# A change to a kernel

A Trainium2 kernel in raw Bass. Each change is traced through the code before it is run; then its result is given, and at the end why.

## The inputs

The reference program's inputs, by name, type and shape:

~~~text
x: float32 [64, 128, 128]
ctx_2048: float32 [64, 77, 256]
mask_BxS2_ik0: int32 [64, 77]
mask_BxS2_if0: int32 [64, 77]
L0_xattn_b: float32 [1]
L0_ffn_k0: bool [256, 512]
L0_ffn_k1: bool [512, 512]
L0_ffn_k2: bool [512, 128]
L0_ffn_s0: float32 []
L0_ffn_s1: float32 []
L0_ffn_s2: float32 []
L1_xattn_W_in: float32 [128, 128]
L1_xattn_b_in: float32 [128]
L1_xattn_g_res: float32 [128]
L1_xattn_g_init: float32 [256]
L1_ffn_W: float32 [8, 128, 128]
L1_ffn_b: float32 [8, 128]
L1_ffn_Wg: float32 [8, 128]
L1_ffn_bg: float32 [8]
~~~

## The kernel

This version passes the check below. Parts that the changes do not touch are left out, as marked.

~~~python
from contextlib import ExitStack
import math
import numpy as np
import concourse.bass as bass
from concourse import mybir
ALU = mybir.AluOpType
ACT = mybir.ActivationFunctionType
F32 = mybir.dt.float32
F16 = mybir.dt.float16
BF16 = mybir.dt.bfloat16
I32 = mybir.dt.int32
U8 = mybir.dt.uint8
# ... lines 13 to 21 left out
class Group:
    def __init__(self, base, i):
        self.n = i * 2 + base
        self.half = i + base // 2
        self.p = base % 2
        self.static = isinstance(i, int)
    def has(self, back):
        return not self.static or self.n >= back
class Signal:
    def __init__(self, sem, per=1):
        self.sem, self.per = sem, per
    def of(self, g, k=None, back=0):
        return g.n * self.per + ((self.per if k is None else k) - back * self.per)
def build(nc, x, ctx, mask, lens, b_attn, k0, k1, k2, s0, s1, s2, w_in, b_in, g_res, g_init, w_moe, b_moe, w_gate, b_gate, out):
    B, S, D = x.shape
    NK, DC = ctx.shape[1], ctx.shape[2]
    F = k0.shape[1]
    FC = F // D
    E = w_moe.shape[0]
    G = 4
    NG = B // G
    HD = D // HEADS
    HR = 32 // HD
    R = HEADS // HR
    W = G * D
    assert S == 128 and D == 128 and W == 512 and NG % 2 == 0 and NG >= 6
    es = ExitStack()
    with es:
        def sb(name, shape, dt=F32):
            return es.enter_context(nc.sbuf_tensor(name, shape, dt))
        def signal(name, per=1):
            return Signal(es.enter_context(nc.semaphore(name)), per)
        ident = sb("ident", [128, 128])
# ... lines 55 to 91 left out
        w_moeT = sb("w_moeT", [D, E * D])
        w_gateT = sb("w_gateT", [D, E])
# ... lines 94 to 96 left out
        bin_b = sb("bin_b", [NK, D])
        battn = sb("battn", [128, 1])
        xa = sb("xa", [128, 2, W])
        cx = sb("cx", [NK, 2, G, DC])
# ... lines 101 to 106 left out
        xn = [sb(f"xn{i}", [128, W]) for i in range(4)]
        qT = sb("qT", [128, W])
        kT = sb("kT", [128, HR, G, NK])
# ... lines 110 to 112 left out
        prT = sb("prT", [NK, G, HEADS, S])
        rden = sb("rden", [128, G, HEADS])
        att = sb("att", [128, W])
# ... lines 116 to 119 left out
        hp0 = sb("hp0", [NK, G, D])
        hp = sb("hp", [NK, G, D])
        endc = sb("endc", [NK, G])
        at_end = sb("at_end", [NK, G, S], BF16)
        bm = sb("bm", [S, G], BF16)
        pick = sb("pick", [NK, 2, G, S])
        dep = sb("dep", [NK, 2, G, D])
        xb = sb("xb", [128, 2, W])
        zT = sb("zT", [128, 2, W], F16)
        h1 = sb("h1", [128, 2, FC, W], F16)
        h2 = sb("h2", [128, 2, FC, W], F16)
# ... lines 131 to 137 stand in the diff
        ge = sb("ge", [128, G, E])
        gs = sb("gs", [128, G])
        gr = sb("gr", [128, G])
        gp = sb("gp", [128, G, E])
        top = sb("top", [128, G, 8])
        topi = sb("topi", [128, G, 8], U32)
# ... lines 144 to 153 stand in the diff
        pc = es.enter_context(nc.psum_tensor("pc", [128, 2, 512], F32))
        loaded = [signal(f"loaded{p}", 48) for p in range(2)]
        stored = [signal(f"stored{p}", 16) for p in range(2)]
        weights_in = signal("weights_in").sem
# ... lines 158 to 162 left out
        a_stats = signal("a_stats")
        a_ve = signal("a_ve")
        a_rstd = signal("a_rstd")
# ... lines 166 to 168 left out
        a_xT = signal("a_xT")
        a_cT = signal("a_cT")
        a_qT = signal("a_qT")
        a_kT = signal("a_kT")
# ... lines 173 to 177 left out
        a_prT = signal("a_prT", 2)
# ... lines 179 to 181 left out
        a_att = signal("a_att")
        a_x1 = signal("a_x1")
# ... lines 184 to 210 left out
        c_yT = signal("c_yT", 2)
        c_proj = signal("c_proj")
        c_x3 = signal("c_x3")
        c_gate = signal("c_gate")
        c_gl = signal("c_gl")
# ... lines 216 to 226 left out
        c_wgt = signal("c_wgt")
        c_wT = signal("c_wT")
        c_wTs = signal("c_wTs")
        c_bias = signal("c_bias")
        c_acc0 = signal("c_acc0")
# ... lines 232 to 248 stand in the diff
        @block.sync
        def _(sp):
            loads = [
                (lens_i[:], lens), (k0_u[:], k0.rearrange("(a p) f -> p a f", p=128)),
# ... lines 253 to 256 left out
                (nat[:, 0:E, :], w_moe.rearrange("e o d -> o e d")), (nat[:, E, :], w_in),
                (nat[0:E, E + 1, :], w_gate), (gres[:], g_res.rearrange("(d a) -> d a", a=1)),
                (bmoe[:], b_moe), (bgate[:], bcast(b_gate, 128)),
                (gpatch[:], bcast(g_init[0:D], NK)), (bin_b[:], bcast(b_in, NK)),
            ]
            assert len(loads) == WEIGHT_LOADS
            def load(g):
                if g.has(2):
                    sp.wait_ge(a_x1.sem, a_x1.of(g, back=2))
                    sp.wait_ge(a_vx.sem, a_vx.of(g, back=2))
                    sp.wait_ge(a_hp0.sem, a_hp0.of(g, back=2))
                    sp.wait_ge(a_mask.sem, a_mask.of(g, back=2))
                sp.dma_start(xa[:, g.p, :].rearrange("s (j d) -> s j d", j=G),
                             x[bass.ds(g.n * G, G)].rearrange("j s d -> s j d")).then_inc(loaded[g.p].sem, 16)
                sp.dma_start(cx[:, g.p], ctx[bass.ds(g.n * G, G)].rearrange("j k d -> k j d")).then_inc(loaded[g.p].sem, 16)
                sp.dma_start(mask_i[:, g.p, :],
                             mask[bass.ds(g.n * G, G)].rearrange("j k -> (j k)").partition_broadcast(128)
                             ).then_inc(loaded[g.p].sem, 16)
            def store(g):
                sp.wait_ge(c_out.sem, c_out.of(g))
                sp.dma_start(out[bass.ds(g.n * G, G)].rearrange("j s d -> s j d"),
                             xo[:, g.p, :].rearrange("s (j d) -> s j d", j=G)).then_inc(stored[g.p].sem, 16)
# ... lines 279 to 293 stand in the diff
        @block.gpsimd
        def _(pool):
            nc.gpsimd.memset(ident[:], 0.0)
            nc.gpsimd.memset(tri[:], 1.0)
# ... lines 298 to 304 left out
            nc.gpsimd.iota(step_i[:], [[1, S]], base=0, channel_multiplier=0)
            nc.gpsimd.iota(rank_i[:], [[0, 1]], base=1, channel_multiplier=1)
            nc.gpsimd.iota(lag_i[:], [[1, NK]], base=0, channel_multiplier=-1)
            nc.gpsimd.iota(expert_i[:], [[1, E]], base=0, channel_multiplier=0)
            nc.gpsimd.iota(row_i[:], [[0, 2]], base=0, channel_multiplier=1).then_inc(made_pool, 1)
            pool.wait_ge(made_pool, 1)
            nc.gpsimd.affine_select(out=ident[:], in_=ident[:], compare_op=ALU.not_equal, fill=1.0, base=0,
                                    pattern=[[-1, 128]], channel_multiplier=1)
            nc.gpsimd.affine_select(out=tri[:], in_=tri[:], compare_op=ALU.is_ge, fill=0.0, base=0,
                                    pattern=[[1, S]], channel_multiplier=-1)
# ... lines 315 to 321 left out
            def rstd(n, g, stats, k, ve_sig, out_sig, k_eps=0):
                pool.wait_ge(stats.sem, stats.of(g, k))
                nc.gpsimd.tensor_tensor(ve[n][:], mv[n][:, :, 1], eps[:, :, k_eps], ALU.add).then_inc(ve_sig.sem, 1)
                pool.wait_ge(ve_sig.sem, ve_sig.of(g, k))
                nc.gpsimd.tensor_tensor(rs[n][:], ve[n][:], neg_half[:], ALU.pow).then_inc(out_sig.sem, 1)
            def patches(g):
                pool.wait_ge(loaded[g.p].sem, 48 * g.half + 48)
                if g.has(2):
                    pool.wait_ge(a_pv.sem, a_pv.of(g, back=2))
                nc.gpsimd.tensor_tensor(spare_pool[:, 0:1], spare_pool[:, 1:2], spare_pool[:, 2:3], ALU.add)
                nc.gpsimd.tensor_copy(vx[:, g.p, :, :, 0:HD],
                                      cx[:, g.p, :, D:2 * D].rearrange("k j (h d) -> k j h d", h=HEADS)
                                      ).then_inc(a_vx.sem, 1)
                pool.wait_ge(a_ss.sem, a_ss.of(g))
                nc.gpsimd.tensor_tensor(ssm[:], ss[:], eps[0:NK, :, 2], ALU.add).then_inc(a_ssm.sem, 1)
# ... lines 337 to 339 left out
                nc.gpsimd.tensor_tensor(hp0[:], cx[:, g.p, :, 0:D], rk[:].unsqueeze(2).to_broadcast([NK, G, D]),
                                        ALU.mult).then_inc(a_hp0.sem, 1)
                pool.wait_ge(a_hp0.sem, a_hp0.of(g))
                if g.has(1):
                    pool.wait_ge(a_scan.sem, a_scan.of(g, back=1))
                nc.gpsimd.tensor_tensor(hp[:], hp0[:], gpatch[:].unsqueeze(1).to_broadcast([NK, G, D]),
                                        ALU.mult).then_inc(a_hp.sem, 1)
            def boundaries(g):
                pool.wait_ge(a_endc.sem, a_endc.of(g))
                if g.has(1):
                    pool.wait_ge(a_cnt.sem, a_cnt.of(g, back=1))
                nc.gpsimd.tensor_tensor(spare_pool[:, 0:1], spare_pool[:, 1:2], spare_pool[:, 2:3], ALU.add)
# ... lines 352 to 375 stand in the diff
            dve.wait_ge(made_pool, 3)
            nc.vector.tensor_copy(step[:], step_i[:])
            nc.vector.tensor_copy(rank[:], rank_i[:])
# ... lines 379 to 385 left out
            nc.vector.tensor_scalar(head_scale[:, 0:1], row_f[:, 0:1], -qs / HD, qs, ALU.mult, ALU.add)
# ... lines 387 to 392 left out
            nc.vector.tensor_tensor_scan(ends[:], lens_f[:], zero_b[:], -1.0, ALU.add, ALU.add)
            nc.vector.tensor_scalar(s_sgn[:, 3:5], s_sgn[:, 0:2], 2.0, -1.0, ALU.mult, ALU.add).then_inc(made_dve, 1)
            dve.wait_ge(made_dve, 4)
            nc.vector.tensor_scalar(wrap[:], ends[:], 0.0, float(S), ALU.is_lt, ALU.mult)
# ... lines 397 to 401 left out
            nc.vector.tensor_tensor(ends[:], ends[:], wrap[:], ALU.add)
            nc.vector.scalar_tensor_tensor(s_sgn[:, 2:3], s_sgn[:, 0:1], s_sgn[:, 1:2], s_raw[:, 2:3], ALU.mult, ALU.mult)
            nc.vector.tensor_scalar(w1[:], k0_d[:], s_sgn[:, 7:8], None, ALU.mult)
            nc.vector.tensor_scalar(w2[:], k1_u[:], s_sgn[:, 5:6], s_sgn[:, 6:7], ALU.mult, ALU.add)
            nc.vector.tensor_scalar(w3[:], k2_u[:], 2.0, -1.0, ALU.mult, ALU.add).then_inc(made_dve, 1)
# ... lines 407 to 409 left out
            nc.vector.tensor_copy(w_moeT[:, 0:512], pa[:, 0, :])
            nc.vector.tensor_copy(w_moeT[:, 512:1024], pa[:, 1, :])
            nc.vector.tensor_scalar(w_inT[:], pa[:, 2, 0:D], gres[:, 0:1], (1 + RMS_EPS) ** -0.5, ALU.mult, ALU.mult)
            nc.vector.tensor_copy(w_gateT[:], pa[:, 2, D:D + E])
            nc.vector.tensor_copy(endsT[:], pa[0:NK, 3, 0:B]).then_inc(made_dve, 1)
            dve.wait_ge(made_dve, 8)
            def stats(n, src, g, k, bn, sig):
                for j in range(G):
                    last = nc.vector.bn_stats(st[n][:, j, :], src[:, j * D:(j + 1) * D])
# ... lines 419 to 424 left out
            def normalise(n, src, g, k, rstd, sig):
                dve.wait_ge(rstd.sem, rstd.of(g, k))
                for j in range(G):
                    last = nc.vector.tensor_scalar(xn[n][:, j * D:(j + 1) * D], src[:, j * D:(j + 1) * D],
                                                   mv[n][:, j, 0:1], rs[n][:, j:j + 1], ALU.subtract, ALU.mult)
                last.then_inc(sig.sem, 1)
# ... lines 431 to 439 stand in the diff
            def a_normalise(g):
                if g.has(1):
                    dve.wait_ge(a_xT.sem, a_xT.of(g, back=1))
                normalise(0, xa[:, g.p, :], g, 1, a_rstd, a_xn)
            def a_softmax(g, q):
                scores = pa[:, :, 0:2 * HR * NK].rearrange("p r (j e k) -> p r j e k", j=2, e=HR)
                dve.wait_ge(a_score.sem, a_score.of(g, q + 1))
                for j in range(2):
                    last = nc.vector.tensor_reduce(mx[:, q, j, :].rearrange("p (r e) -> p r e", r=R), scores[:, :, j], X, ALU.max)
                last.then_inc(a_max.sem, 1)
                dve.wait_ge(a_max.sem, a_max.of(g, q + 1))
                if g.has(1):
                    dve.wait_ge(a_turn.sem, a_turn.of(g, q + 1, back=1))
                for j in range(2):
                    last = nc.vector.tensor_tensor(
                        pr[:, q, :, j], scores[:, :, j],
                        mx[:, q, j, :].rearrange("p (r e) -> p r e", r=R).unsqueeze(3).to_broadcast([128, R, HR, NK]),
                        ALU.subtract)
                last.then_inc(a_sub.sem, 1)
            def a_boundary(g):
                dve.wait_ge(a_cnt.sem, a_cnt.of(g))
                nc.vector.tensor_scalar(bm[:], pa[:, 3, 0:G], 1.0, None, ALU.min).then_inc(a_bm.sem, 1)
            def a_depool(g):
                dve.wait_ge(a_scan.sem, a_scan.of(g))
                if g.has(2):
                    dve.wait_ge(c_proj.sem, c_proj.of(g, back=2))
                nc.vector.tensor_tensor(dep[:, g.p], pa[0:NK, 2, :].rearrange("k (j d) -> k j d", j=G),
                                        bin_b[:].unsqueeze(1).to_broadcast([NK, G, D]), ALU.add).then_inc(a_dep.sem, 1)
                dve.wait_ge(a_cum.sem, a_cum.of(g))
                nc.vector.tensor_scalar(pick[:, g.p], pa[0:NK, 3, :].rearrange("k (j s) -> k j s", j=G), 1.0, rank[:, 0:1],
                                        ALU.max, ALU.is_equal).then_inc(a_pick.sem, 1)
            def a_end(g):
                dve.wait_ge(a_pv.sem, a_pv.of(g))
                po = pa[:, 0:2, 0:2 * HEADS * (HD + 1)].rearrange("p b (j h c) -> p b j h c", j=2, h=HEADS)
# ... lines 474 to 481 left out
                last.then_inc(a_att.sem, 1)
                dve.wait_ge(a_att.sem, a_att.of(g))
                nc.vector.tensor_tensor(xb[:, g.p, :], att[:], xa[:, g.p, :], ALU.add).then_inc(a_x1.sem, 1)
            def b_start(g):
                dve.wait_ge(a_x1.sem, a_x1.of(g))
                stats(1, xb[:, g.p, :], g, 1, b_bn, b_stats)
            def b_normalise(g):
                if g.has(1):
                    dve.wait_ge(b_psum.sem, b_psum.of(g, 1, back=1))
                normalise(1, xb[:, g.p, :], g, 1, b_rstd, b_xn)
            def b_low(g, k):
                dve.wait_ge(b_hi.sem, b_hi.of(g, k + 1))
                src = pb[:, k % 2, :]
                if k == 0:
                    last = nc.vector.tensor_tensor(zT[:, 1, :], src, zT[:, 0, :], ALU.subtract)
                else:
                    h = h1 if k <= FC else h2
                    last = nc.vector.scalar_tensor_tensor(h[:, 1, (k - 1) % FC, :], src, 0.0, h[:, 0, (k - 1) % FC, :],
                                                          ALU.max, ALU.subtract)
                last.then_inc(b_lo.sem, 1)
            def b_end(g):
                k = 2 * FC + 1
                dve.wait_ge(b_psum.sem, b_psum.of(g, k + 1))
                nc.vector.scalar_tensor_tensor(xc[:, g.p, :], pb[:, k % 2, :], s_sgn[:, 2:3], xb[:, g.p, :],
                                               ALU.mult, ALU.add).then_inc(b_x2.sem, 1)
# ... lines 507 to 509 left out
            def c_normalise(g, k):
                if g.has(1):
                    dve.wait_ge(c_turn.sem, c_turn.of(g, k, back=1))
                normalise(1 + k, xc[:, g.p, :] if k == 1 else xd[:], g, k, c_rstd, c_xn)
            def c_mid(g):
                dve.wait_ge(c_proj.sem, c_proj.of(g))
                nc.vector.tensor_tensor(xd[:], pc[:, 1, :], xc[:, g.p, :], ALU.add).then_inc(c_x3.sem, 1)
                dve.wait_ge(c_x3.sem, c_x3.of(g))
                stats(3, xd[:], g, 2, c_bn, c_stats)
            def c_gates(g):
                dve.wait_ge(c_gate.sem, c_gate.of(g))
                nc.vector.tensor_tensor(gl[:], pc[:, 1, 0:G * E].rearrange("p (j e) -> p j e", j=G),
                                        bgate[:].unsqueeze(1).to_broadcast([128, G, E]), ALU.add).then_inc(c_gl.sem, 1)
                dve.wait_ge(c_gl.sem, c_gl.of(g))
                nc.vector.tensor_reduce(gm[:], gl[:], X, ALU.max).then_inc(c_gm.sem, 1)
                dve.wait_ge(c_gm.sem, c_gm.of(g))
                nc.vector.tensor_tensor(gd[:], gl[:], gm[:].unsqueeze(2).to_broadcast([128, G, E]),
                                        ALU.subtract).then_inc(c_gd.sem, 1)
            def c_gates2(g):
                dve.wait_ge(c_ge.sem, c_ge.of(g))
                nc.vector.tensor_reduce(gs[:], ge[:], X, ALU.add).then_inc(c_gs.sem, 1)
# ... lines 531 to 533 left out
                nc.vector.tensor_tensor(gp[:], ge[:], gr[:].unsqueeze(2).to_broadcast([128, G, E]),
# ... lines 535 to 548 left out
                for t in range(2):
                    last = nc.vector.tensor_tensor(hit[:, t], expert[:].unsqueeze(1).to_broadcast([128, G, E]),
                                                   topf[:, :, t:t + 1].to_broadcast([128, G, E]), ALU.is_equal)
                last.then_inc(c_hit.sem, 1)
                dve.wait_ge(c_hit.sem, c_hit.of(g))
                for t in range(2):
# ... lines 555 to 574 stand in the diff
                        last = nc.vector.tensor_scalar(acc[:, cols], src, w, None, ALU.mult)
# ... lines 576 to 643 stand in the diff
        @block.scalar
        def _(act):
            act.wait_ge(made_pool, 3)
            nc.scalar.activation(decayT[:], lag2[:], ACT.Exp, scale=-float(DT)).then_inc(made_act, 1)
            act.wait_ge(made_dve, 8)
            def a_turned(g):
# ... lines 650 to 659 stand in the diff
                act.wait_ge(loaded[g.p].sem, 48 * g.half + 48)
                if g.has(1):
                    act.wait_ge(a_ssm.sem, a_ssm.of(g, back=1))
                for j in range(G):
                    last = nc.scalar.activation(sq[:, j, :], cx[:, g.p, j, :], ACT.Square, accum_out=ss[:, j:j + 1])
                last.then_inc(a_ss.sem, 1)
            def a_exponent(g, q):
                act.wait_ge(a_sub.sem, a_sub.of(g, q + 1))
                flat = pr[:, q].rearrange("p r j e k -> p (r j e k)")
                nc.scalar.activation(flat, flat, ACT.Exp).then_inc(a_exp.sem, 1)
            def a_turned_back(g, q):
                act.wait_ge(a_turn.sem, a_turn.of(g, q + 1))
                if g.has(1):
                    act.wait_ge(a_pv.sem, a_pv.of(g, back=1))
                for j in range(2):
                    last = nc.scalar.activation(prT[:, 2 * q + j].rearrange("k (b h) s -> k b (h s)", b=2),
                                                pa[0:NK, 2 * j:2 * j + 2, :], ACT.Copy)
                last.then_inc(a_prT.sem, 1)
            def b_high(g, k):
                act.wait_ge(b_psum.sem, b_psum.of(g, k + 1))
                src = pb[:, k % 2, :]
                if k == 0:
                    if g.has(1):
                        act.wait_ge(b_psum.sem, b_psum.of(g, 1 + FC, back=1))
                    last = nc.scalar.activation(zT[:, 0, :], src, ACT.Copy)
                else:
                    h = h1 if k <= FC else h2
                    last = nc.scalar.activation(h[:, 0, (k - 1) % FC, :], src, ACT.Relu)
                last.then_inc(b_hi.sem, 1)
            def c_turned(g, k):
                act.wait_ge(c_turn.sem, c_turn.of(g, k))
                if k == 1:
                    if g.has(1):
# ... lines 693 to 741 stand in the diff
        def _(pe):
            pe.wait_ge(made_pool, 2 + 1)
            pe.wait_ge(weights_in, 16 * WEIGHT_LOADS)
            for e in range(E):
                pe.transpose(pa[:, e // 4, (e % 4) * D:(e % 4 + 1) * D], nat[:, e, :], ident[:])
            pe.transpose(pa[:, 2, 0:D], nat[:, E, :], ident[:])
            pe.transpose(pa[:, 2, D:D + E], nat[0:E, E + 1, :], ident[0:E, 0:E])
            pe.wait_ge(made_dve, 6)
            pe.transpose(pa[0:NK, 3, 0:B], ends[:], ident[0:B, 0:B]).then_inc(made_pe, 1)
# ... lines 751 to 753 left out
            def turn4(dst, src, rows=128):
                for j in range(G):
                    last = pe.transpose(dst[:, j * rows:(j + 1) * rows], src(j), ident[0:rows, 0:rows])
# ... lines 757 to 768 stand in the diff
                    pe.wait_ge(a_kT.sem, a_kT.of(g))
                    pe.wait_ge(a_mask.sem, a_mask.of(g))
# ... lines 771 to 776 stand in the diff
                for r in range(R):
                    rows = slice(32 * r, 32 * r + 32)
                    row = slice(32 * r, 32 * r + 1)
                    pe.matmul(pa[:, r, 0:2 * n], ones_bf[row, :],
                              mask_b[row, 2 * q * NK:(2 * q + 2) * NK].rearrange("o (j k) -> o j k", j=2)
                              .unsqueeze(2).to_broadcast([1, 2, HR, NK]), start=True, stop=False)
                for j in range(2):
                    for r in range(R):
                        rows = slice(32 * r, 32 * r + 32)
                        b = 2 * q + j
                        last = pe.matmul(pa[:, r, j * n:(j + 1) * n], qT[rows, b * S:(b + 1) * S], kT[rows, :, b, :],
                                         start=False, stop=(j == 1))
                last.then_inc(a_score.sem, 1)
            def a_turn_back(g, q):
                if q == 0:
                    pe.wait_ge(a_sub.sem, a_sub.of(g, 2))
                else:
                    pe.wait_ge(a_prT.sem, a_prT.of(g, 1))
                pe.wait_ge(a_exp.sem, a_exp.of(g, q + 1))
                for j in range(2):
                    for h in range(HEADS):
                        last = pe.transpose(pa[0:NK, 2 * j + h // 4, (h % 4) * S:(h % 4 + 1) * S],
                                            pr[:, q, h // HR, j, h % HR, :], ident[:])
                last.then_inc(a_turn.sem, 1)
            def a_values(g, j):
                if j == 0:
                    pe.wait_ge(a_prT.sem, a_prT.of(g, 2))
                    pe.wait_ge(a_vx.sem, a_vx.of(g))
                for h in range(HEADS):
                    at = ((j % 2) * HEADS + h) * (HD + 1)
                    last = pe.matmul(pa[:, j // 2, at:at + HD + 1], prT[:, j, h, :], vx[:, g.p, j, h, :],
# ... lines 808 to 815 stand in the diff
                last.then_inc(a_cnt.sem, 1)
                pe.wait_ge(a_hp.sem, a_hp.of(g))
                pe.matmul(pa[0:NK, 2, :], decayT[:], hp[:].rearrange("k j d -> k (j d)"), start=True, stop=True
                          ).then_inc(a_scan.sem, 1)
            def a_cumulate(g):
                pe.wait_ge(a_bm.sem, a_bm.of(g))
                for j in range(G):
                    last = pe.matmul(pa[0:NK, 3, j * S:(j + 1) * S], bm[:, j:j + 1].to_broadcast([S, NK]), tri[:],
                                     start=True, stop=True)
                last.then_inc(a_cum.sem, 1)
            def b_turns(g):
                pe.wait_ge(b_xn.sem, b_xn.of(g))
                if g.has(1):
                    pe.wait_ge(b_lo.sem, b_lo.of(g, back=1))
                turn4(pb[:, 0, :], lambda j: xn[1][:, j * D:(j + 1) * D]).then_inc(b_psum.sem, 1)
            def b_layer(g, k):
# ... lines 832 to 834 left out
                elif g.has(1):
                    pe.wait_ge(b_x2.sem, b_x2.of(g, back=1))
# ... lines 837 to 849 left out
            def b_last(g):
                k = 2 * FC + 1
                pe.wait_ge(b_lo.sem, b_lo.of(g))
                for j in range(G):
                    for i in range(FC):
                        for part in range(2):
# ... lines 856 to 963 stand in the diff
        'L0_ffn_s0', 'L0_ffn_s1', 'L0_ffn_s2', 'L1_xattn_W_in', 'L1_xattn_b_in', 'L1_xattn_g_res', 'L1_xattn_g_init',
        'L1_ffn_W', 'L1_ffn_b', 'L1_ffn_Wg', 'L1_ffn_bg']
def kernel(**inputs):
# ... lines 967 to 980 left out
~~~

## The check

Each version is built for the chip and then run in the instruction-level simulator with its race detector on. The run must end, and the outputs must be finite and agree with the reference within bounds. A version can fail by a data race, a semaphore race, a deadlock, NaN or inf, wrong values, a read of memory that it has not written, or a refusal by the build. The simulator fills memory that was never written with NaN and refuses most reads of bytes that still belong to an earlier tile. The race detector takes semaphore waits and drains, with what follows from them, as order. Queue order serves between TensorE's matmuls and transposes, except in the row-tile case below; on another engine it does not order a compute instruction's write after an earlier compute instruction's read, whatever the distance. It also counts as data races, when nothing orders them, two engines on one PSUM bank and 32-partition quadrant, reads included; two matmuls from different row tiles of one tiling mode into one bank and quadrant; and two Pool instructions in which different Q7 cores both read or both write the same 16 partitions, the cores being counted from each operand's start partition. A wait on an engine's compute instruction covers its earlier compute instructions. Most reads of SBUF or PSUM bytes last written under another tensor's name are refused, padding included.

## Change 1, to the kernel above

~~~diff
--- before.py
+++ after.py
@@ -131,7 +131,7 @@
         xc = sb("xc", [128, 2, W])
         y3T = sb("y3T", [128, W])
         xd = sb("xd", [128, W])
-        y4T = sb("y4T", [128, W])
+        y4T = sb("y4T", [128, 2, W])
         gl = sb("gl", [128, G, E])
         gm = sb("gm", [128, G])
         gd = sb("gd", [128, G, E])
@@ -144,10 +144,10 @@
         topf = sb("topf", [128, G, 8])
         hit = sb("hit", [128, 2, G, E])
         hitw = sb("hitw", [128, 2, G, E])
-        wgt = sb("wgt", [128, G, E])
+        wgt = sb("wgt", [128, 2, G, E])
         wT = sb("wT", [E, W])
-        acc0 = sb("acc0", [128, W])
-        acc1 = sb("acc1", [128, W])
+        acc0 = sb("acc0", [128, 2, W])
+        acc1 = sb("acc1", [128, 2, W])
         xo = sb("xo", [128, 2, W])
         pa = es.enter_context(nc.psum_tensor("pa", [128, 4, 512], F32))
         pb = es.enter_context(nc.psum_tensor("pb", [128, 2, 512], F32))
@@ -232,17 +232,17 @@
         c_moe = signal("c_moe", 2 * G)
         c_sum = signal("c_sum", E * G)
         c_out = signal("c_out")
-        PAIRS = NG // 2 - 2
+        PAIRS = NG // 2 - 3
         def pipeline(eng, steps):
-            steps(Group(0, 0), None, None)
-            steps(Group(1, 0), Group(0, 0), None)
-            steps(Group(2, 0), Group(1, 0), Group(0, 0))
-            steps(Group(3, 0), Group(2, 0), Group(1, 0))
+            def groups(it, i, last=NG - 1):
+                return [Group(it - d, i) if 0 <= it - d <= last else None for d in range(5)]
+            for it in range(6):
+                steps(*groups(it, 0))
             with eng.Fori(0, PAIRS) as i:
-                steps(Group(4, i), Group(3, i), Group(2, i))
-                steps(Group(5, i), Group(4, i), Group(3, i))
-            steps(None, Group(NG - 1, 0), Group(NG - 2, 0))
-            steps(None, None, Group(NG - 1, 0))
+                steps(*groups(6, i))
+                steps(*groups(7, i))
+            for it in range(NG, NG + 4):
+                steps(*groups(it, 0))
         def bcast(ap, n):
             return ap.partition_broadcast(n)
         block = es.enter_context(nc.Block())
@@ -279,15 +279,16 @@
             load(Group(0, 0))
             for dst, src in loads:
                 sp.dma_start(dst, src).then_inc(weights_in, 16)
-            load(Group(1, 0))
-            load(Group(2, 0))
-            with sp.Fori(0, NG // 2 - 2) as i:
-                load(Group(3, i))
+            for n in range(1, 5):
+                load(Group(n, 0))
+            with sp.Fori(0, NG // 2 - 3) as i:
                 store(Group(0, i))
-                load(Group(4, i))
+                load(Group(5, i))
                 store(Group(1, i))
+                load(Group(6, i))
+            store(Group(NG - 6, 0))
             load(Group(NG - 1, 0))
-            for n in range(NG - 4, NG):
+            for n in range(NG - 5, NG):
                 store(Group(n, 0))
             for p in range(2):
                 sp.wait_ge(stored[p].sem, 16 * (NG // 2))
@@ -352,24 +353,26 @@
                 for j in range(G):
                     last = nc.gpsimd.tensor_scalar(at_end[:, j, :], step[:], endc[:, j:j + 1], None, ALU.is_equal)
                 last.then_inc(a_at.sem, 1)
-            def steps(a, b, c):
-                if a:
-                    rstd(0, a, a_stats, 1, a_ve, a_rstd)
+            def add_up(g):
+                pool.wait_ge(c_sum.sem, c_sum.of(g))
+                if g.has(2):
+                    pool.wait_ge(stored[g.p].sem, 16 * g.half)
+                nc.gpsimd.tensor_tensor(xo[:, g.p, :], acc0[:, g.p, :], acc1[:, g.p, :], ALU.add).then_inc(c_out.sem, 1)
+            def steps(p, a, b, c, e):
                 if b:
                     rstd(1, b, b_stats, 1, b_ve, b_rstd)
                 if c:
                     rstd(2, c, c_stats, 1, c_ve, c_rstd, 1)
                 if a:
-                    patches(a)
+                    boundaries(a)
+                if p:
+                    rstd(0, p, a_stats, 1, a_ve, a_rstd)
                 if c:
                     rstd(3, c, c_stats, 2, c_ve, c_rstd)
-                if a:
-                    boundaries(a)
-                if c:
-                    pool.wait_ge(c_sum.sem, c_sum.of(c))
-                    if c.has(2):
-                        pool.wait_ge(stored[c.p].sem, 16 * c.half)
-                    nc.gpsimd.tensor_tensor(xo[:, c.p, :], acc0[:], acc1[:], ALU.add).then_inc(c_out.sem, 1)
+                if p:
+                    patches(p)
+                if e:
+                    add_up(e)
             pipeline(pool, steps)
         @block.vector
         def _(dve):
@@ -431,9 +434,11 @@
             def a_start(g):
                 dve.wait_ge(loaded[g.p].sem, 48 * g.half + 48)
                 stats(0, xa[:, g.p, :], g, 1, a_bn, a_stats)
+            def a_masks(g):
                 if g.has(1):
                     dve.wait_ge(a_score.sem, a_score.of(g, back=1))
                 nc.vector.tensor_scalar(mask_b[:], mask_i[:, g.p, :], -1.0, -NEG, ALU.add, ALU.mult).then_inc(a_mask.sem, 1)
+            def a_ends(g):
                 if g.has(1):
                     dve.wait_ge(a_at.sem, a_at.of(g, back=1))
                 nc.vector.tensor_copy(endc[:], endsT[:, bass.ds(g.n * G, G)]).then_inc(a_endc.sem, 1)
@@ -555,20 +560,21 @@
                     last = nc.vector.tensor_tensor(hitw[:, t], hit[:, t], top[:, :, t:t + 1].to_broadcast([128, G, E]), ALU.mult)
                 last.then_inc(c_hitw.sem, 1)
                 dve.wait_ge(c_hitw.sem, c_hitw.of(g))
-                nc.vector.tensor_tensor(wgt[:], hitw[:, 0], hitw[:, 1], ALU.add).then_inc(c_wgt.sem, 1)
+                nc.vector.tensor_tensor(wgt[:, g.p], hitw[:, 0], hitw[:, 1], ALU.add).then_inc(c_wgt.sem, 1)
             def c_bias_in(g):
-                if g.has(1):
-                    dve.wait_ge(c_out.sem, c_out.of(g, back=1))
+                if g.has(2):
+                    dve.wait_ge(c_out.sem, c_out.of(g, back=2))
                 dve.wait_ge(c_bias.sem, c_bias.of(g))
-                nc.vector.tensor_tensor(acc0[:], pc[:, 1, :], xd[:], ALU.add).then_inc(c_acc0.sem, 1)
-                dve.wait_ge(c_acc0.sem, c_acc0.of(g))
+                nc.vector.tensor_tensor(acc0[:, g.p], pc[:, 1, :], xd[:], ALU.add).then_inc(c_acc0.sem, 1)
             def c_experts(g, j, half):
                 dve.wait_ge(c_moe.sem, c_moe.of(g, 2 * j + half + 1))
+                if j == 0 and half == 0:
+                    dve.wait_ge(c_acc0.sem, c_acc0.of(g))
                 cols = slice(j * D, (j + 1) * D)
                 for e in range(4 * half, 4 * half + 4):
                     src = pc[:, half, (e % 4) * D:(e % 4 + 1) * D]
-                    w = wgt[:, j, e:e + 1]
-                    acc = acc1 if e % 2 else acc0
+                    w = wgt[:, g.p, j, e:e + 1]
+                    acc = (acc1 if e % 2 else acc0)[:, g.p, :]
                     if e >= 2:
                         dve.wait_ge(c_sum.sem, c_sum.of(g, E * j + e - 1))
                     if e == 1:
@@ -576,68 +582,73 @@
                     else:
                         last = nc.vector.scalar_tensor_tensor(acc[:, cols], src, w, acc[:, cols], ALU.mult, ALU.add)
                     last.then_inc(c_sum.sem, 1)
-            def steps(a, b, c):
-                if a:
-                    a_start(a)
+            def steps(p, a, b, c, e):
                 if b:
                     b_start(b)
                 if c:
                     c_start(c)
                 if a:
-                    a_normalise(a)
+                    a_ends(a)
+                    a_softmax(a, 0)
                 if b:
                     b_normalise(b)
+                if e:
+                    c_experts(e, 0, 0)
+                    c_experts(e, 0, 1)
                 if c:
                     c_normalise(c, 1)
                 if b:
                     b_low(b, 0)
                 if a:
-                    a_softmax(a, 0)
+                    a_softmax(a, 1)
                 if b:
                     b_low(b, 1)
+                    b_low(b, 2)
+                if e:
+                    c_experts(e, 1, 0)
                 if c:
                     c_mid(c)
                 if b:
-                    b_low(b, 2)
-                if a:
-                    a_softmax(a, 1)
+                    b_low(b, 3)
+                if e:
+                    c_experts(e, 1, 1)
+                if p:
+                    a_start(p)
+                if b:
+                    b_low(b, 4)
                 if c:
                     c_normalise(c, 2)
                 if b:
-                    b_low(b, 3)
-                    b_low(b, 4)
+                    b_low(b, 5)
+                if p:
+                    a_masks(p)
+                    a_normalise(p)
                 if c:
                     c_gates(c)
-                if b:
-                    b_low(b, 5)
+                if e:
+                    c_experts(e, 2, 0)
+                if b:
+                    b_low(b, 6)
                 if c:
                     c_gates2(c)
-                if b:
-                    b_low(b, 6)
+                if e:
+                    c_experts(e, 2, 1)
+                if b:
+                    b_low(b, 7)
+                if a:
+                    a_boundary(a)
+                if b:
+                    b_low(b, 8)
+                if a:
+                    a_depool(a)
                 if c:
                     c_bias_in(c)
-                    c_experts(c, 0, 0)
-                if b:
-                    b_low(b, 7)
-                if c:
-                    c_experts(c, 0, 1)
-                    c_experts(c, 1, 0)
-                if a:
-                    a_boundary(a)
-                if b:
-                    b_low(b, 8)
-                if c:
-                    c_experts(c, 1, 1)
-                    c_experts(c, 2, 0)
-                if a:
-                    a_depool(a)
-                if c:
-                    c_experts(c, 2, 1)
-                    c_experts(c, 3, 0)
+                if e:
+                    c_experts(e, 3, 0)
                 if b:
                     b_end(b)
-                if c:
-                    c_experts(c, 3, 1)
+                if e:
+                    c_experts(e, 3, 1)
                 if a:
                     a_end(a)
             pipeline(dve, steps)
@@ -650,10 +661,10 @@
                 act.wait_ge(a_xT.sem, a_xT.of(g))
                 if g.has(1):
                     act.wait_ge(a_score.sem, a_score.of(g, back=1))
-                nc.scalar.activation(qT[:], pa[:, 0, :], ACT.Copy).then_inc(a_qT.sem, 1)
+                nc.scalar.activation(qT[:], pa[:, 2, :], ACT.Copy).then_inc(a_qT.sem, 1)
                 act.wait_ge(a_cT.sem, a_cT.of(g))
                 for e in range(HR):
-                    last = nc.scalar.activation(kT[:, e], pa[:, 1, 0:G * NK].rearrange("p (j k) -> p j k", j=G),
+                    last = nc.scalar.activation(kT[:, e], pa[:, 3, 0:G * NK].rearrange("p (j k) -> p j k", j=G),
                                                 ACT.Copy, scale=head_scale[:, e:e + 1])
                 last.then_inc(a_kT.sem, 1)
             def a_squares(g):
@@ -693,49 +704,52 @@
                         act.wait_ge(c_proj.sem, c_proj.of(g, back=1))
                     nc.scalar.activation(y3T[:], pc[:, 0, :], ACT.Copy).then_inc(c_yT.sem, 1)
                 else:
-                    if g.has(1):
-                        act.wait_ge(c_moe.sem, c_moe.of(g, back=1))
-                    nc.scalar.activation(y4T[:], pc[:, 0, :], ACT.Copy).then_inc(c_yT.sem, 1)
+                    if g.has(2):
+                        act.wait_ge(c_moe.sem, c_moe.of(g, back=2))
+                    nc.scalar.activation(y4T[:, g.p], pc[:, 0, :], ACT.Copy).then_inc(c_yT.sem, 1)
             def c_gate_exp(g):
                 act.wait_ge(c_gd.sem, c_gd.of(g))
                 nc.scalar.activation(ge[:], gd[:], ACT.Exp).then_inc(c_ge.sem, 1)
             def c_weights_turned(g):
                 act.wait_ge(c_wT.sem, c_wT.of(g))
                 nc.scalar.activation(wT[:], pc[0:E, 0, :], ACT.Copy).then_inc(c_wTs.sem, 1)
-            def steps(a, b, c):
-                if a:
-                    a_squares(a)
-                    a_turned(a)
+            def steps(p, a, b, c, e):
                 if b:
                     b_high(b, 0)
+                if a:
+                    a_exponent(a, 0)
                 if c:
                     c_turned(c, 1)
                 if b:
                     b_high(b, 1)
                 if a:
-                    a_exponent(a, 0)
+                    a_exponent(a, 1)
                 if b:
                     b_high(b, 2)
                     b_high(b, 3)
+                if a:
+                    a_turned_back(a, 0)
+                if b:
+                    b_high(b, 4)
                 if c:
                     c_turned(c, 2)
-                if a:
-                    a_exponent(a, 1)
-                if b:
-                    b_high(b, 4)
-                if a:
-                    a_turned_back(a, 0)
+                if p:
+                    a_squares(p)
+                if a:
+                    a_turned_back(a, 1)
+                if b:
+                    b_high(b, 5)
                 if c:
                     c_gate_exp(c)
                 if b:
-                    b_high(b, 5)
                     b_high(b, 6)
-                if a:
-                    a_turned_back(a, 1)
+                if p:
+                    a_turned(p)
+                if b:
+                    b_high(b, 7)
                 if c:
                     c_weights_turned(c)
                 if b:
-                    b_high(b, 7)
                     b_high(b, 8)
             pipeline(act, steps)
         @block.tensor
@@ -757,12 +771,11 @@
                 return last
             def a_turns(g):
                 if g.has(1):
-                    pe.wait_ge(a_x1.sem, a_x1.of(g, back=1))
-                    pe.wait_ge(a_att.sem, a_att.of(g, back=1))
+                    pe.wait_ge(a_prT.sem, a_prT.of(g, back=1))
                 pe.wait_ge(loaded[g.p].sem, 48 * g.half + 48)
-                turn4(pa[:, 1, :], lambda j: cx[:, g.p, j, 0:D], NK).then_inc(a_cT.sem, 1)
+                turn4(pa[:, 3, :], lambda j: cx[:, g.p, j, 0:D], NK).then_inc(a_cT.sem, 1)
                 pe.wait_ge(a_xn.sem, a_xn.of(g))
-                turn4(pa[:, 0, :], lambda j: xn[0][:, j * D:(j + 1) * D]).then_inc(a_xT.sem, 1)
+                turn4(pa[:, 2, :], lambda j: xn[0][:, j * D:(j + 1) * D]).then_inc(a_xT.sem, 1)
             def a_scores(g, q):
                 if q == 0:
                     pe.wait_ge(a_qT.sem, a_qT.of(g))
@@ -771,6 +784,7 @@
                     if g.has(1):
                         pe.wait_ge(a_dep.sem, a_dep.of(g, back=1))
                         pe.wait_ge(a_pick.sem, a_pick.of(g, back=1))
+                        pe.wait_ge(a_att.sem, a_att.of(g, back=1))
                 else:
                     pe.wait_ge(a_sub.sem, a_sub.of(g, q))
                 n = HR * NK
@@ -808,8 +822,11 @@
                                      start=True, stop=True)
                 if j == G - 1:
                     last.then_inc(a_pv.sem, 1)
-            def a_count(g):
+            def a_count(g, p):
                 pe.wait_ge(a_prT.sem, a_prT.of(g, 2))
+                if p:
+                    pe.wait_ge(a_qT.sem, a_qT.of(p))
+                    pe.wait_ge(a_kT.sem, a_kT.of(p))
                 pe.wait_ge(a_at.sem, a_at.of(g))
                 for j in range(G):
                     last = pe.matmul(pa[:, 3, j:j + 1], at_end[:, j, :], ones_bf[0:NK, 0:1], start=True, stop=True)
@@ -856,108 +873,126 @@
                             last = pe.matmul(pb[:, k % 2, j * D:(j + 1) * D], h2[:, part, i, j * S:(j + 1) * S], w3[:, i, :],
                                              start=(i == 0 and part == 0), stop=(i == FC - 1 and part == 1))
                 last.then_inc(b_psum.sem, 1)
-            def c_turns(g, k):
+            def expert_bank_read(e, j, half):
+                if e:
+                    pe.wait_ge(c_sum.sem, c_sum.of(e, E * j + 4 * (half + 1)))
+            def c_turns(g, k, e):
                 pe.wait_ge(c_xn.sem, c_xn.of(g, k))
+                expert_bank_read(e, k - 1, 0)
                 if k == 1 and g.has(1):
-                    pe.wait_ge(c_sum.sem, c_sum.of(g, back=1))
+                    pe.wait_ge(c_acc0.sem, c_acc0.of(g, back=1))
                 turn4(pc[:, 0, :], lambda j: xn[1 + k][:, j * D:(j + 1) * D]).then_inc(c_turn.sem, 1)
-            def c_project(g):
+            def c_project(g, e):
                 pe.wait_ge(c_yT.sem, c_yT.of(g, 1))
                 pe.wait_ge(a_dep.sem, a_dep.of(g))
                 pe.wait_ge(a_pick.sem, a_pick.of(g))
+                expert_bank_read(e, 0, 1)
                 for j in range(G):
                     cols = slice(j * S, (j + 1) * S)
                     pe.matmul(pc[:, 1, cols], y3T[:, cols], w_inT[:], start=True, stop=False)
                     last = pe.matmul(pc[:, 1, cols], pick[:, g.p, j, :], dep[:, g.p, j, :], start=False, stop=True)
                 last.then_inc(c_proj.sem, 1)
-            def c_gate_scores(g):
+            def c_gate_scores(g, e):
                 pe.wait_ge(c_yT.sem, c_yT.of(g, 2))
-                for j in range(G):
-                    last = pe.matmul(pc[:, 1, j * E:(j + 1) * E], y4T[:, j * S:(j + 1) * S], w_gateT[:], start=True, stop=True)
+                expert_bank_read(e, 1, 1)
+                for j in range(G):
+                    last = pe.matmul(pc[:, 1, j * E:(j + 1) * E], y4T[:, g.p, j * S:(j + 1) * S], w_gateT[:],
+                                     start=True, stop=True)
                 last.then_inc(c_gate.sem, 1)
-            def c_weight_turns(g):
+            def c_weight_turns(g, e):
                 pe.wait_ge(c_wgt.sem, c_wgt.of(g))
-                for j in range(G):
-                    last = pe.transpose(pc[0:E, 0, j * S:(j + 1) * S], wgt[:, j, :], ident[:])
+                expert_bank_read(e, 2, 0)
+                for j in range(G):
+                    last = pe.transpose(pc[0:E, 0, j * S:(j + 1) * S], wgt[:, g.p, j, :], ident[:])
                 last.then_inc(c_wT.sem, 1)
-            def c_biases(g):
+            def c_biases(g, e):
                 pe.wait_ge(c_wTs.sem, c_wTs.of(g))
+                expert_bank_read(e, 2, 1)
                 for j in range(G):
                     last = pe.matmul(pc[:, 1, j * D:(j + 1) * D], wT[:, j * S:(j + 1) * S], bmoe[:], start=True, stop=True)
                 last.then_inc(c_bias.sem, 1)
-            def c_experts(g, j, half):
-                if j == 0 and half == 1:
+            def c_experts(g, j, half, c):
+                if j == 0:
                     pe.wait_ge(c_acc0.sem, c_acc0.of(g))
-                if j > 0:
-                    pe.wait_ge(c_sum.sem, c_sum.of(g, E * (j - 1) + 4 * (half + 1)))
-                pe.matmul(pc[:, half, :], y4T[:, j * S:(j + 1) * S], w_moeT[:, half * 512:(half + 1) * 512],
+                    if g.has(1):
+                        pe.wait_ge(c_sum.sem, c_sum.of(g, back=1))
+                elif c is None:
+                    expert_bank_read(g, j - 1, half)
+                elif half == 0:
+                    after = {1: c_yT.of(c, 1), 2: c_yT.of(c, 2), 3: c_wTs.of(c)}[j]
+                    pe.wait_ge((c_wTs if j == 3 else c_yT).sem, after)
+                else:
+                    after = {1: c_x3, 2: c_gl, 3: c_acc0}[j]
+                    pe.wait_ge(after.sem, after.of(c))
+                pe.matmul(pc[:, half, :], y4T[:, g.p, j * S:(j + 1) * S], w_moeT[:, half * 512:(half + 1) * 512],
                           start=True, stop=True).then_inc(c_moe.sem, 1)
-            def steps(a, b, c):
-                if a:
-                    a_turns(a)
+            def steps(p, a, b, c, e):
+                if a:
+                    a_scores(a, 0)
+                if e:
+                    c_experts(e, 0, 0, c)
+                    c_experts(e, 0, 1, c)
                 if b:
                     b_turns(b)
-                if c:
-                    c_turns(c, 1)
+                if a:
+                    a_scores(a, 1)
+                if c:
+                    c_turns(c, 1, e)
                 if b:
                     b_layer(b, 1)
-                if a:
-                    a_scores(a, 0)
-                if c:
-                    c_project(c)
-                if b:
                     b_layer(b, 2)
+                if c:
+                    c_project(c, e)
+                if e:
+                    c_experts(e, 1, 0, c)
+                if b:
                     b_layer(b, 3)
                 if a:
-                    a_scores(a, 1)
-                if c:
-                    c_turns(c, 2)
+                    a_turn_back(a, 0)
+                if e:
+                    c_experts(e, 1, 1, c)
                 if b:
                     b_layer(b, 4)
                 if c:
-                    c_gate_scores(c)
-                if a:
-                    a_turn_back(a, 0)
+                    c_turns(c, 2, e)
                 if b:
                     b_layer(b, 5)
-                if c:
-                    c_weight_turns(c)
                 if a:
                     a_turn_back(a, 1)
+                if c:
+                    c_gate_scores(c, e)
+                if e:
+                    c_experts(e, 2, 0, c)
+                if p:
+                    a_turns(p)
                 if b:
                     b_layer(b, 6)
-                if c:
-                    c_biases(c)
-                    c_experts(c, 0, 0)
-                    c_experts(c, 0, 1)
+                if e:
+                    c_experts(e, 2, 1, c)
+                if a:
+                    a_values(a, 0)
+                    a_values(a, 1)
+                if a:
+                    a_count(a, p)
                 if b:
                     b_layer(b, 7)
-                if a:
-                    a_count(a)
-                if c:
-                    c_experts(c, 1, 0)
-                if a:
-                    a_values(a, 0)
-                if c:
-                    c_experts(c, 1, 1)
+                if c:
+                    c_weight_turns(c, e)
+                if a:
+                    a_values(a, 2)
+                    a_values(a, 3)
                 if b:
                     b_layer(b, 8)
                 if a:
                     a_cumulate(a)
-                    a_values(a, 1)
-                if c:
-                    c_experts(c, 2, 0)
-                if a:
-                    a_values(a, 2)
-                if c:
-                    c_experts(c, 2, 1)
-                    c_experts(c, 3, 0)
+                if c:
+                    c_biases(c, e)
+                if e:
+                    c_experts(e, 3, 0, c)
                 if b:
                     b_last(b)
-                if c:
-                    c_experts(c, 3, 1)
-                if a:
-                    a_values(a, 3)
+                if e:
+                    c_experts(e, 3, 1, c)
             pipeline(pe, steps)
 WEIGHT_LOADS = 16
 _INS = ['x', 'ctx_2048', 'mask_BxS2_ik0', 'mask_BxS2_if0', 'L0_xattn_b', 'L0_ffn_k0', 'L0_ffn_k1', 'L0_ffn_k2',
~~~

### Trace

1. Inventory, in diff order.
   - `y4T`, `wgt`, `acc0`, `acc1` gain a two-slot dimension.
   - `pipeline` becomes five-deep (p, a, b, c, e), with `PAIRS = NG // 2 - 3`.
   - SP issues loads 1 to 4 first, then alternates store and load.
   - Pool gets `add_up(e)`, with `boundaries(a)` before `rstd(0, p)` and `patches(p)`.
   - DVE splits `a_start` into `a_start`, `a_masks`, `a_ends`; the `c_acc0` wait moves into `c_experts`; the order changes.
   - ACT reads `pa` banks 2 and 3 in `a_turned`; `y4T` is slotted.
   - PE: `a_turns` writes banks 2 and 3, `a_scores` gains an `a_att` wait, `a_count` waits on p, and the `pc` banks alternate between c and e.

2. Group arithmetic. Static trips are it=0..5. The loop gives it=6,7 plus 2i, the last being 6+2(NG/2-3)-1 = NG-1, and the tail runs NG..NG+3. For NG=8 the loop runs once (its 6 and 7). At it=NG+3 only e=NG-1 lives. Loop bases are at least 2, so `has` being true there is right. Each stage sees every group exactly once.

3. SP. Loads 0..4; trip i does store 2i, load 2i+5, store 2i+1, load 2i+6. The last trip, i=NG/2-4, ends with store NG-7 and load NG-2. Then come store NG-6, load NG-1 and stores NG-5..NG-1. Could a store block a load that it needs? Store 0 needs `c_out` of group 0 at it 4; load 5 is first used at it 5. `add_up(2)` needs store 0, already issued. Load n+2 waits on `a_x1` of n, set at it n+1. No cycle forms there.

4. `pa` banks 2 and 3. `a_turns(p)` waits `a_prT.of(g, back=1)` = 2·p.n, both `a_turned_back` calls of a. Those follow a's scores, which waited on `a_dep` and `a_pick` of the group before, so DVE's older reads of both banks are finished. Then `a_count(a, p)` overwrites bank 3 and the scan bank 2, behind `pe.wait_ge(a_qT.sem, a_qT.of(p))` and the `a_kT` wait. While ACT reads 2 and 3, `a_values` 0 and 1 write bank 0 only. Banks are kept apart.

5. The removed `a_x1` and `a_att` waits in `a_turns` protected banks 0 and 1 against `a_end`. `a_turns` no longer touches them; `a_scores` q=0 now has `pe.wait_ge(a_att.sem, a_att.of(g, back=1))`. At setup, `pa` banks 0 to 3 are all copied out before the one increment on `endsT`; PE's wait after it may lie in lines left out, but bank 3's reader carries the same increment as bank 1's.

6. `pc` bank 0: `c_experts(e,0,0)` waits `c_acc0(e)` (whose bias followed `c_wTs`) and all earlier `c_sum`. `c_turns(c,1)` waits sum 4 of e; expert (1,0) waits `c_yT` 1; `c_turns(c,2)` waits sum 8+4; expert (2,0) waits `c_yT` 2; `c_weight_turns` waits 16+4; expert (3,0) waits `c_wTs`. Each writer therefore has its last reader closed.

7. `pc` bank 1: expert (0,1), `c_project` at sum 8, expert (1,1) at `c_x3`, gate scores at 16, expert (2,1) at `c_gl`, biases at 24, expert (3,1) at `c_acc0`. At the last trip c is None, and `expert_bank_read(g, j - 1, half)` takes over. At it 3, e is None and bank reads are skipped, since no expert has run. Both ends agree.

8. Slots. `acc0[g.p]` is rewritten after `c_out` of g-2. `acc1[g.p]` is first written one trip later, by the same DVE, so that wait serves too. `y4T[g.p]` waits `c_moe` of g-2. `wgt[g.p]` has no new wait: is DVE's read in experts of g-2 ordered before the write? In the same trip `c_experts(e,0,0)` at e=2 waits `c_sum.of(g-1, 1)`, later than all of g-2's sums, and it precedes `c_gates2`. A wait on an engine's compute instruction covers its earlier compute instructions, so this is ordered.

9. `xd`: `c_bias_in` lost its wait on `c_acc0`. Could `c_mid` of the next group overwrite `xd` while it is read? `c_experts(e,0,0)` holds `dve.wait_ge(c_acc0.sem, c_acc0.of(g))` for that group, ahead of `c_mid(c)`. It also orders `acc0` before its read by the expert sums.

10. Pool reuse. `hp0` of p is written before the `a_scan` wait; is the earlier read of `hp0` for `hp` finished? `rstd(0, p)` waits on Pool's own `a_ve` before `patches(p)`, covering all earlier Pool instructions. `hp` itself waits `a_scan` of a, issued in the same trip by `a_count`, which needs only last trip's `a_hp`. `ve[0]` is freed through `a_stats(p)`, issued by DVE after it waited on the last `a_rstd`.

11. DVE reuse. `stats(0, ...)` for p overwrites `mv[0]`, which a's normalise read; `a_softmax(a,0)` has waited on `a_score`, downstream of `a_xn(a)`. `mask_b` waits for both scores of a. `att` is rewritten after `b_start` waited on the previous `a_x1`. `qT` and `kT` are rewritten after `a_score` of a.

12. Deadlock, a middle trip.
   - PE: scores 0, experts (0,0),(0,1), `b_turns`, scores 1. DVE: softmax 0, `b_normalise`, both expert halves, `c_normalise` 1, `b_low` 0. These agree.
   - `c_project` needs ACT's `c_turned` 1, behind `b_high` 0 and exponent 0; both are already fed.
   - Expert (1,1) needs `c_x3`, after DVE's expert (1,0), which PE issued earlier. `c_turns` 2 needs `rstd(3)`, behind `rstd(0,p)`, fed by `a_start(p)` before `c_normalise` 2.
   - ACT's `a_turned_back` 1 needs the transposes after layer 5. DVE's `b_low` 5 follows, then `a_normalise(p)`, then PE `a_turns(p)`.
   - DVE's `c_gates` needs gate scores, issued before `a_turns`. `a_count` needs `a_turned(p)`, behind `b_high` 6, whose layer 6 precedes. `a_cumulate` needs `a_boundary`, after `b_low` 7, whose layer 7 precedes.
   - `c_bias_in` needs `c_out` of e-1, from the previous trip.

   Some waits inside `b_layer` are left out, but its order in k is unchanged. No cycle was found.

13. Dep and pick. `a_depool(a=n)` waits `c_proj` of n-2, which is c in the same trip (it=n+1), issued early on PE. The distance equals the old one.

14. Legality and space. `add_up` reads and writes SBUF only; all slot indices are Python ints. Growth is about 6 KiB per partition; the total cannot be formed from the printed lines. Partition 0 starts keep Pool cores aligned. Every new slot is written before it is read.

15. Weighing: no fault survives. The riskiest new access is PE and ACT using `pa` banks 2 and 3 for p amid a's work, closed by the `a_prT` wait before and the `a_qT`/`a_kT` waits in `a_count`. The expected result is a pass.

Verdict before the run: it passes the check (chance of passing: 87 in 100).

### Result

The version passed the check.

## Why change 1 passed

A near version deadlocked:

~~~text
DeadlockException: Deadlock detected!
simulate(): machine quiescent with 20 timeline(s) still parked — deadlock:
  core 0 I-1018: parked on SemWait { wait: SyncWait { sync_type: semaphore, id: 100, ant_name: Some("loaded0"), wait_mode: sem_ge_imm, wait_value: Some(144), wait_reg: None }, receive_overhead_ns: 7 }
  core 0 I-2822: parked on SemWait { wait: SyncWait { sync_type: semaphore, id: 157, ant_name: Some("c_turn"), wait_mode: sem_ge_imm, wait_value: Some(4), wait_reg: None }, receive_overhead_ns: 8 }
[cut]
~~~

From that version to this one:

~~~diff
--- before.py
+++ after.py
@@ -280,13 +280,14 @@
             for dst, src in loads:
                 sp.dma_start(dst, src).then_inc(weights_in, 16)
-            load(Group(1, 0))
-            load(Group(2, 0))
-            with sp.Fori(0, NG // 2 - 2) as i:
-                load(Group(3, i))
+            for n in range(1, 5):
+                load(Group(n, 0))
+            with sp.Fori(0, NG // 2 - 3) as i:
                 store(Group(0, i))
-                load(Group(4, i))
+                load(Group(5, i))
                 store(Group(1, i))
+                load(Group(6, i))
+            store(Group(NG - 6, 0))
             load(Group(NG - 1, 0))
-            for n in range(NG - 4, NG):
+            for n in range(NG - 5, NG):
                 store(Group(n, 0))
             for p in range(2):
~~~

It could most easily have broken on the SP queue. The five-deep pipeline produces `c_out` of group 0 only at it 4, where `add_up(e)` is the last Pool step. That step sits behind `rstd(0, p)` and `patches(p)` for p = 4. So load 4 must be issued before store 0; `for n in range(1, 5):` does that. Afterwards store 0 (it 4) precedes load 5 (it 5), and store 1 precedes load 6.

The near version kept `load(Group(3, i))`, `store(Group(0, i))`, `load(Group(4, i))`. Load 4 then sits behind store 0, which waits `c_out`, which waits Pool, which waits `a_stats` of group 4, which waits load 4.

The message fits. `loaded0` >= 144 is 48*2+48, group 4. `c_turn` >= 4 is group 1, k = 2, taking two per group (its line is left out). The parked instructions are likely DVE in `a_start` and ACT in `c_turned`: DVE runs `a_start(p)` before `c_normalise(c, 2)`, which feeds that turn.

In the three-deep kernel c was group 0 at it 2, so store 0 needed no load 4. The rule, from the code: a queue that blocks on a store must already have issued every load which that store's result waits on.

On a chip. No chip run of this version is shown, and a pass in the simulator leaves that open.

The trace in hindsight. The forecast was right. Step 3 decided it: it asked whether a store can block a needed load, and its counts recompute (store 0 at it 4, load 5 at it 5, last trip ending with store NG-7 and load NG-2).

Step 10 is false in "which needs only last trip's `a_hp`": `a_count(a, p)` also waits `a_prT`, `a_at`, and `a_qT` and `a_kT` of p. Its conclusion stands, since `rstd(0, p)` precedes `patches(p)` on Pool.

Step 15 named the `pa` banks as riskiest; the near run shows the SP order was a real one. Steps 5 and 12 rest partly on left-out lines (setup waits, `b_layer`). The result settles for the checker the doubts on setup banks, wait cycles and space.

To carry over. When a pipeline is deepened so that an output appears more trips after its load, recheck the load/store order on the in-order queue: every load on that queue which the output waits on, directly or through an engine's earlier steps, must be issued before the store that waits on it.
